# A change to a kernel

A Trainium2 kernel in raw Bass. Each change is traced through the code before it is run; then its result is given, and at the end why.

## The inputs

The reference program's inputs, by name, type and shape:

~~~text
L0_attn_a_x: float32 [4, 1024, 128]
L0_attn_a_Wk: float32 [128, 128]
L0_attn_a_Wq: float32 [128, 128]
L0_attn_a_Wv: float32 [128, 128]
L0_attn_a_Wo: float32 [128, 128]
L0_attn_a_bo: float32 [128]
L0_attn_a_kln_w: float32 [8]
L0_attn_a_kln_b: float32 [8]
L0_attn_a_qln_w: float32 [8]
L0_attn_a_qln_b: float32 [8]
L0_attn_b_ternary_factor_u: float32 [1024, 128]
L0_attn_b_ternary_factor_v: float32 [1024, 128]
L0_ffn_ln1_g: float32 [128]
L0_ffn_ln1_b: float32 [128]
L0_ffn_attn_w: float32 [128, 128]
L0_ffn_ln2_g: float32 [128]
L0_ffn_ln2_b: float32 [128]
L0_ffn_gate_w: float32 [8, 128]
L0_ffn_gate_proj: float32 [8, 512, 128]
L0_ffn_up_proj: float32 [8, 512, 128]
L0_ffn_down_proj: float32 [8, 128, 512]
~~~

## The kernel

This version passes the check below. Parts that the changes do not touch are left out, as marked.

~~~python
from contextlib import ExitStack
import concourse.bass as bass
from concourse import mybir
F32 = mybir.dt.float32
F32R = mybir.dt.float32r
BF16 = mybir.dt.bfloat16
U32 = mybir.dt.uint32
I32 = mybir.dt.int32
ALU = mybir.AluOpType
ACT = mybir.ActivationFunctionType
AX = mybir.AxisListType
P = 128
BATCH, SEQ, DIM = 4, 1024, 128
TILES = SEQ // P
ALL = BATCH * TILES
HALF = 512
# ... lines 17 to 28 left out
TOP = 2
UNROLL = 8
# ... lines 31 to 33 left out
NB = TOP * ALL + EXPERTS - 1
# ... lines 35 to 39 left out
CLEARED = range(0, NB, RING)
# ... lines 41 to 54 left out
def row_moments(dve, link, stats, mean, spread, work, tiles, spread_twice=None):
    even, odd = stats[:, 0:tiles, 1], stats[:, 0:tiles, 4]
    link(dve.tensor_tensor(mean, even, odd, ALU.add))
    link(dve.tensor_tensor(work, even, odd, ALU.subtract))
# ... lines 59 to 75 left out
    both = k["x_dev"][:, plain.start:twice.stop]
# ... lines 77 to 79 left out
    both = slice(plain.start, twice.stop)
# ... lines 81 to 97 left out
def setup_phase(nc, d, k):
    with ExitStack() as ctx, ExitStack() as phase:
        def sb(name, shape, dt=F32):
            return ctx.enter_context(nc.sbuf_tensor(name, shape, dt))
# ... lines 102 to 131 left out
        def _(sp):
            sp.dma_start(k["x"][:, 0:TILES * DIM].rearrange("p (n e) -> p n e", e=DIM),
                         d["x"][0].rearrange("(n p) e -> p n e", p=P)).then_inc(x_in, 16)
            for i, name in enumerate(("ln1_g", "ln1_b", "ln2_g", "ln2_b")):
                sp.dma_start(k["ln_cols"][:, i:i + 1], d[name].rearrange("(p a) -> p a", a=1)).then_inc(col_in, 16)
# ... lines 137 to 149 left out
        def _(act):
# ... lines 151 to 155 left out
            gains, biases = (k["ln_cols"][:, i:i + 1] for i in (2, 3))
# ... lines 157 to 159 left out
            act.copy(plain_w[:, 0:DIM], small_turned[:, 0:DIM])
            act.wait_ge(row_zero, 1)
            act.copy(constant_row[:, P - 1:P], k["ln_cols"][:, 1:2]).then_inc(row_done, 1)
            act.wait_ge(gates_full, 1)
            act.copy(gained_w[:, DIM + EXPERTS:], gate_ps[:, 0:EXPERTS])
            act.copy(k["gate_bias"][:, :], gate_ps[:, EXPERTS:2 * EXPERTS]).then_inc(gates_done, 1)
            act.wait_ge(folded_full, 1)
            act.copy(plain_w[:, DIM:DIM + EXPERTS], gate_ps[:, 2 * EXPERTS:3 * EXPERTS]).then_inc(folded_done, 1)
            act.wait_ge(folded_done, 1)
            act.activation(gained_w[:, 0:DIM + EXPERTS], plain_w[:, 0:DIM + EXPERTS], ACT.Identity, scale=k["ln_cols"][:, 0:1]).then_inc(gained_done, 1)
            act.wait_ge(weights_full, 1)
            act.copy(k["head_w"][:, :], weight_ps[:, 0:HEAD_COLS]).then_inc(copied, 1)
        @block.gpsimd
        def _(pool):
            pool.memset(k["ident"][:, :], 0.0).then_inc(ident_zero, 1)
            pool.memset(k["mask"][:, :], 0.0).then_inc(ident_zero, 1)
            pool.wait_ge(ident_zero, 2)
            pool.affine_select(out=k["ident"][:, :], in_=k["ident"][:, :], compare_op=ALU.not_equal, fill=1.0,
# ... lines 178 to 190 left out
            pool.tensor_tensor(centring[:, :], centring[:, :], k["ident"][:, :], ALU.add).then_inc(centring_done, 1)
            pool.affine_select(out=folding[:, :], in_=k["ident"][:, :], compare_op=ALU.not_equal, fill=-1.0,
# ... lines 193 to 200 left out
        def _(dve):
            dve.memset(ones_row[:, :], 1.0).then_inc(ones_done, 1)
            dve.wait_ge(ident_done, 1)
            dve.tensor_copy(k["ident16"][:, :], k["ident"][:, :]).then_inc(ident16_done, 1)
# ... lines 205 to 212 left out
            for t in range(TILES):
                dve.tensor_scalar(k["a_z"][:, t, :], k["x"][:, t * DIM:(t + 1) * DIM], k["a_mean"][:, t:t + 1], k["a_rstd"][:, t:t + 1],
                                  ALU.subtract, ALU.mult)
# ... lines 216 to 234 left out
        def _(pe):
            pe.wait_ge(ident_done, 1)
            pe.wait_ge(small_in, 32)
            pe.transpose(small_turned[:, 0:DIM], small_raw[:, 0, :], k["ident"][:, :])
            pe.transpose(small_turned[:, DIM:DIM + EXPERTS], small_raw[0:EXPERTS, 1, :],
                         k["ident"][0:EXPERTS, 0:EXPERTS]).then_inc(small_full, 1)
# ... lines 241 to 260 left out
def attention_phase(nc, d, k):
# ... lines 262 to 269 left out
    with ExitStack() as ctx, ExitStack() as phase:
        def sb(name, shape, dt=F32):
            return ctx.enter_context(nc.sbuf_tensor(name, shape, dt))
# ... lines 273 to 437 left out
        def _(sp):
# ... lines 439 to 441 left out
            def clear_sent(name):
                for n in CLEARED:
                    m = min(RING, NB - n)
# ... lines 445 to 481 left out
        def _(pe):
            def turn_tiles(u, src, tiles, *made):
                out = u.next()
                u.wait_empty(pe, *made)
                for i, t in enumerate(tiles):
                    mm = pe.transpose(out[:, i * P:(i + 1) * P], src(t), k["ident"][:, :])
# ... lines 488 to 630 left out
        def _(act):
# ... lines 632 to 640 left out
            def empty_z(u, tiles):
                src = u.next()
                u.wait_full(act)
                act.copy(zT[:, tiles[0] * P:(tiles[-1] + 1) * P], src[:, 0:len(tiles) * P]).then_inc(u.free(), 1)
            def projected(u, t):
                src = u.next()
                u.wait_full(act)
                act.copy(qk[:, t, :, :, :].rearrange("p a h s -> p (a h s)"), src[:, 0:2 * DIM])
                act.copy(v_next[:, t, :, :].rearrange("p h s -> p (h s)"), src[:, 2 * DIM:3 * DIM]).then_inc(u.free(), 1)
                return u.n
            def values(u, made):
                for n in made:
                    u.wait_emptied(act, n)
                act.copy(v1[:, :, :, 0:HD], v_next[:, :, :, :]).then_inc(v_ready, 1)
            def empty(u, dst):
                src = u.next()
                u.wait_full(act)
                act.copy(dst, src[:, :]).then_inc(u.free(), 1)
# ... lines 659 to 663 left out
            def empty_out(G):
                act.wait_ge(weighed, G + 1)
                act.copy(oT[:, :], o_acc[:, :]).then_inc(o_free, 1)
# ... lines 667 to 723 left out
        def _(pool):
# ... lines 725 to 736 left out
            def stack_keys(nb, g):
# ... lines 738 to 742 left out
                pool.tensor_tensor(ks[:, :, :, 2 * HD:3 * HD].bitcast(F32R), key, ks[:, :, :, 0:HD], ALU.subtract)
                pool.tensor_copy(ks[:, :, :, HD:2 * HD], ks[:, :, :, 0:HD]).then_inc(stack_ready, 1)
            def stack_queries(nb, g):
# ... lines 746 to 751 left out
                pool.tensor_tensor(qs[:, :, :, HD:2 * HD].bitcast(F32R), query, qs[:, :, :, 0:HD], ALU.subtract)
# ... lines 753 to 807 left out
        def _(dve):
# ... lines 809 to 818 left out
            def token_norm(link, nb):
                dve.wait_ge(dev_ready, 2 * nb)
                link(dve.reciprocal(rstd[:, :], dev[:, :]))
                for t in range(TILES):
                    ins = dve.tensor_scalar(z[:, t, :], x_tile(nb, t), mean[:, t:t + 1], rstd[:, t:t + 1], ALU.subtract, ALU.mult)
# ... lines 824 to 860 left out
            def stack_first(link):
# ... lines 862 to 866 left out
                dve.tensor_tensor(ks[:, :, :, 2 * HD:3 * HD].bitcast(F32R), key, ks[:, :, :, 0:HD], ALU.subtract)
                dve.tensor_tensor(qs[:, :, :, HD:2 * HD].bitcast(F32R), query, qs[:, :, :, 0:HD], ALU.subtract)
# ... lines 869 to 877 left out
            def shift(u, link, g, n, made):
# ... lines 879 to 884 left out
                dve.scalar_tensor_tensor(out=lo.bitcast(F32R), in0=maxima[:, mine, :, 0], scalar=-1.0, in1=hi,
                                         op0=ALU.mult, op1=ALU.subtract).then_inc(shift_ready, 1)
# ... lines 887 to 964 left out
                    u.next()
            u.next()
            group(u, link, 0, 0, False, False, True)
            before = link.n
            for b in range(BATCH - 1):
                link, u = Link(dve, link_sem, before + b * LINKS_BATCH), Units(b, UNITS_BEFORE)
                for g in (1, 2, 3):
                    group(u, link, b, g, True, True, True)
                group(u, link, b + 1, 0, True, True, True)
                assert link.n == LINKS_BATCH, link.n
            b = BATCH - 1
            link, u = Link(dve, link_sem, before + b * LINKS_BATCH), Units(b, UNITS_BEFORE)
            for g in (1, 2, 3):
                group(u, link, b, g, True, False, g < GROUPS - 1)
            dve.wait_ge(half_stats, 1)
            half_moments(dve, link, k, 0).then_inc(half_var, 1)
            for n in range(HALVES_OF):
                normalise(u, link, GROUPS - 1, n)
            dve.wait_ge(half_dev, 1)
            half_scales(dve, link, k, 0)
            u.n += HALVES_OF
            add_x(u, link, b, [add_out(u, link, b, n) for n in range(HALVES_OF)])
        phase.close()
        clear_semaphores(nc, sems)
def moe_phase(nc, d, k, name, first_time, out_dram=None, first_half=0):
    GROUPS_ALL = ALL // GTOK
    HALF_GROUPS = GROUPS_ALL // HALVES
    COLS = GTOK * DIM
    DOWNS = EXPERTS
    CHUNKS = 3 * EXPERTS
    RAWS = 12
    FACTOR_PARTS = CH * DIM // HALF
    HALF_TILES = ALL // HALVES
    FLAT = HALF_TILES * EXPERTS
# ... lines 999 to 1004 stand in the diff
    SUMS_FROM, BACK_AFTER, ADDS_FROM, ADDS_PAIR = 18, HALF_NB + 12, HALF_NB + 7, 3
    with ExitStack() as ctx, ExitStack() as phase:
        def sb(n, shape, dt=F32):
            return ctx.enter_context(nc.sbuf_tensor(f"{name}_{n}", shape, dt))
        sems = []
        def sem(n):
            sems.append(ctx.enter_context(nc.semaphore(f"{name}_{n}")))
            return sems[-1]
        def pair(n):
            return [ctx.enter_context(nc.psum_tensor(f"{name}_{n}{i}", [P, HALF], F32)) for i in range(2)]
        LAST = ALL - TILES
        mean2, work2, spread2, dev2, rstd2 = (sb(n, [P, HALF_TILES]) for n in ("mean2", "work2", "spread2", "dev2", "rstd2"))
        h = sb("h", [P, ALL * DIM])
        away2, slope, y_away = (sb(n, [P, HALF_TILES]) for n in ("away2", "slope", "y_away"))
        raw_logits = sb("raw_logits", [P, ALL, 2 * EXPERTS])
        rows = [k["rows0"], sb("rows1", [P, HALF_TILES, ROW])]
        logits, pick, other, chosen = (sb(n, [P, ALL, EXPERTS]) for n in ("logits", "pick", "other", "chosen"))
        count0, count1, place = (sb(n, [P, HALF_TILES, EXPERTS]) for n in ("count0", "count1", "place"))
        rank = sb("rank", [P, EXPERTS])
        blocks_int = sb("blocks_int", [P, EXPERTS], U32)
        parts, reach0, reach1 = (sb(n, [P, 2, EXPERTS]) for n in ("parts", "reach0", "reach1"))
        rest, jump = (sb(n, [P, EXPERTS]) for n in ("rest", "jump"))
        open_rows, firsts, half_blocks = k["open_rows"], k["firsts"], k["half_blocks"]
        kept_tallies = sb("kept_tallies", [P, 2, HALF_TILES, EXPERTS])
        beyond, places_of = sb("beyond", [P, HALF_TILES, EXPERTS]), sb("places_of", [P, TOP, HALF_TILES, EXPERTS])
        staged = sb("staged", [P, CH * DIM])
        at_block = staged[:, 0:NB * ZONES * EXPERTS].rearrange("p (n e) -> p n e", e=ZONES * EXPERTS)
        expert_sum, zone, code_of = sb("expert_sum", [P, NB]), sb("zone", [P, NB]), sb("code_of", [P, NB])
        expert_of = sb("expert_of", [1, NB], I32)
        row_of32, row_of = sb("row_of32", [P, TOP, ALL]), sb("row_of", [P, TOP, ALL], U32)
        first_at = sb("first_at", [P, ALL])
        best, second = k["best"], k["second"]
        ratio, share = k["ratio"], k["share"]
        raw = [k[n][:, i * HALF:(i + 1) * HALF] for n in ("uv", "uvT") for i in range(FACTOR_PARTS)]
        raw += [sb(f"raw{i}", [P, HALF])[:, :] for i in range(RAWS - len(raw))]
        w_hi, w_lo = ([sb(f"w_{part}{i}", [P, UNITS * P], F32R) for i in range(2)] for part in ("hi", "lo"))
# ... lines 1041 to 1048 stand in the diff
        y_rows = [sb(f"y_rows{i}", [P, DIM]) for i in range(RESULTS)]
        sent_rows, back_rows = k["sent_rows", name], k["back_rows"]
        flat_rows = [r[:, :, :].rearrange("p t e -> p (t e)") for r in rows]
        norm, normT = inner, silu
        gate, up, out = pair("gate"), pair("up"), pair("out")
        inner_turn = out
        t_turn, y_ps = (ctx.enter_context(nc.psum_tensor(f"{name}_{n}", [P, HALF], F32)) for n in ("t_turn", "y_ps"))
        tally = [t_turn, y_ps]
        raw_in = [sem(f"raw_in{i}") for i in range(RAWS)]
        weight_full, weight_hi, weight_free, down_taken = (
            sem(n) for n in ("weight_full", "weight_hi", "weight_free", "down_taken"))
        link_sem, stats_done, var_ready, dev_ready, scale_ready = (
            sem(n) for n in ("link", "stats_done", "var_ready", "dev_ready", "scale_ready"))
        last_stats, y_part, added, second_scaled, late_y_done = (
            sem(n) for n in ("last_stats", "y_part", "added", "second_scaled", "late_y_done"))
        y_done, norm_ready, turn_full, normT_ready, product_full, product_free = (
            sem(n) for n in ("y_done", "norm_ready", "turn_full", "normT_ready", "product_full", "product_free"))
        norm_kept, gap_ready, ratio_ready = (sem(n) for n in ("norm_kept", "gap_ready", "ratio_ready"))
        chosen_ready, counts_full, counts_taken, places_ready, table_ready, x_summed = (
            sem(n) for n in ("chosen_ready", "counts_full", "counts_taken", "places_ready", "table_ready", "x_summed"))
        early_ready = sem("early_ready")
        sent, scattered = (k[n, name] for n in ("sent", "scattered"))
        if not first_time:
            sems.extend(sent)
            sems.extend(scattered)
        loaded = [sem(f"loaded{i}") for i in range(UNROLL)]
        t_turned, t32_ready, goes_ready, t_hi_ready, t_lo_ready, gate_full, up_full, inner_turned, y_full, y_ready = (
            sem(n) for n in ("t_turned", "t32_ready", "goes_ready", "t_hi_ready", "t_lo_ready", "gate_full", "up_full",
                             "inner_turned", "y_full", "y_ready"))
        silu_ready, inner_ready, innerT_ready = (
            [sem(f"{n}{i}") for i in range(2)] for n in ("silu_ready", "inner_ready", "innerT_ready"))
        landed = [sem(f"landed{g}") for g in range(GROUPS_ALL)]
        first_added, token_done = sem("first_added"), sem("token_done")
        out_stored = sem("out_stored")
        weights_kept, weights_in = sem("weights_kept"), sem("weights_in")
# ... lines 1084 to 1111 left out
        def _(sp):
# ... lines 1113 to 1127 left out
            def load(n):
                sp.dma_start(t_rows[n % UNROLL][:, :], sent_rows[n * P:(n + 1) * P, :]).then_inc(loaded[n % UNROLL], 16)
# ... lines 1130 to 1133 left out
            def kept_by(n):
                return KEPT * len(prepared) * (n - UNROLL) // (NB - UNROLL)
            def bring_back(a):
                sp.wait_ge(x_summed, SUM_PARTS)
                for i, s in enumerate(scattered):
                    sp.wait_ge(s, scattered_by((HALF_NB, NB)[a], i))
# ... lines 1140 to 1149 left out
            for n in range(UNROLL):
# ... lines 1151 to 1154 left out
            for n in range(UNROLL, NB):
                if n == FULL_NB:
                    sp.wait_ge(sent[1], 16 * SENT)
                sp.wait_ge(goes_ready, n - UNROLL + 1)
# ... lines 1159 to 1164 left out
            if first_time:
                sp.wait_ge(weights_kept, 16 * KEPT * len(prepared))
                for i, s in enumerate(scattered):
                    sp.wait_ge(s, scattered_by(NB, i))
# ... lines 1169 to 1182 left out
        def _(pe):
            def turn_weight(c):
# ... lines 1185 to 1189 left out
                for j in range(BLOCKS):
                    mm = pe.transpose(out[c % 2][:, j * P:(j + 1) * P], raw[c % RAWS][:, j * P:(j + 1) * P], k["ident"][:, :])
                mm.then_inc(weight_full, 1)
            def head(a):
                def turn_group(g):
# ... lines 1195 to 1198 left out
                    for t in range(GTOK):
                        mm = pe.transpose(gate[g % 2][:, t * P:(t + 1) * P], norm[g % 2][:, t * DIM:(t + 1) * DIM], k["ident"][:, :])
# ... lines 1201 to 1203 left out
                for i, g in enumerate(mine):
# ... lines 1205 to 1208 left out
                    for j in range(PAIRS):
                        if q:
                            pe.wait_ge(product_free, PAIRS * (q - 1) + j + 1)
                        for t in range(2):
                            at = (2 * j + t) * P
                            mm = pe.matmul(up[j][:, t * HEAD_COLS:(t + 1) * HEAD_COLS], normT[g % 2][:, at:at + P], k["head_w"][:, :],
# ... lines 1215 to 1220 left out
                    pe.matmul(tally[a][:, 2 * FLAT:2 * FLAT + P], k["ones"][:, :], k["below"][:, :], start=True, stop=True)
                pe.wait_ge(chosen_ready, a + 1 - first_half)
                flat = chosen[:, tiles(a), :].rearrange("p t e -> p (t e)")
                pe.matmul(tally[a][:, 0:FLAT], k["below"][:, :], flat, start=True, stop=True)
                pe.matmul(tally[a][:, FLAT:2 * FLAT], k["ones"][:, :], flat, start=True, stop=True).then_inc(counts_full, 1)
            if not first_half:
                head(0)
            if first_time:
                for c in range(2):
                    turn_weight(c)
            if not first_half:
                count(0)
            if first_time:
                for c in range(2, DOWNS):
                    turn_weight(c)
            head(1)
            if first_time:
                pe.wait_ge(factors_in, 32)
                for i in range(FACTOR_PARTS):
                    if i < 2:
                        pe.wait_ge(weight_free, CHUNKS - DOWNS - 1 + i)
                    else:
                        pe.wait_ge(factors_kept, i - 1)
                    for j in range(HALF // DIM):
                        at = i * HALF + j * DIM
                        mm = pe.transpose(out[i % 2][:, j * P:(j + 1) * P], staged[:, at:at + DIM], k["ident"][:, :])
                    mm.then_inc(factors_turned, 1)
                count(1)
                pe.wait_ge(factors_kept, FACTOR_PARTS)
                pe.wait_ge(weight_free, CHUNKS - DOWNS)
                pe.wait_ge(down_taken, DOWNS)
                pe.wait_ge(early_ready, 1)
            else:
                count(1)
# ... lines 1255 to 1261 stand in the diff
                pe.matmul(to[:, :], t_hi[i][:, :], w_hi[w][:, cols], start=False, stop=False)
                return pe.matmul(to[:, :], t_hi[i][:, :], w_lo[w][:, cols], start=False, stop=True)
            def turn_inner(b):
                p = b % 2
                pe.wait_ge(inner_ready[p], b // 2 + 1)
                if b >= 2:
                    pe.wait_ge(innerT_ready[p], b // 2)
                for ib in range(BLOCKS):
                    mm = pe.transpose(inner_turn[p][:, ib * P:(ib + 1) * P], inner[p][:, ib * P:(ib + 1) * P], k["ident"][:, :])
                mm.then_inc(inner_turned, 1)
            def down(b, e):
                p = b % 2
                pe.wait_ge(innerT_ready[p], b // 2 + 1)
                if not b:
                    pe.wait_ge(counts_taken, 1)
                if b:
                    pe.wait_ge(y_ready, b)
                for ib in range(BLOCKS):
                    mm = pe.matmul(y_ps[:, 0:DIM], innerT[p][:, ib * P:(ib + 1) * P], w_down[:, ds(e * INTER + ib * DIM, DIM)],
                                   start=(ib == 0), stop=(ib == BLOCKS - 1))
                mm.then_inc(y_full, 1)
            def expert(b):
                if b == FULL_NB:
                    pe.wait_ge(table_ready, 1)
# ... lines 1286 to 1308 stand in the diff
                turn_inner(b)
                down(b - 1, experts.pop(b - 1))
            down(NB - 1, experts.pop(NB - 1))
        @block.scalar
        def _(act):
            def normalise(g):
                a = g // HALF_GROUPS
                twice = half_columns(a)[2].start - a * HALF_TILES
                if g - GROUPS_BEFORE >= 2:
                    act.wait_ge(turn_full, g - GROUPS_BEFORE - 1)
                for t in range(GTOK):
                    at = g * GTOK + t
                    ins = act.activation(norm[g % 2][:, t * DIM:(t + 1) * DIM], k["x"][:, at * DIM:(at + 1) * DIM], ACT.Identity,
                                         bias=k["x_away"][:, at:at + 1], scale=k["x_rstd"][:, twice + at:twice + at + 1])
                ins.then_inc(norm_ready, 1)
            def plain_rows(g):
                plain = half_columns(1)[1].start - HALF_TILES
                for t in range(g * GTOK, (g + 1) * GTOK):
                    ins = act.activation(h[:, t * DIM:(t + 1) * DIM], k["x"][:, t * DIM:(t + 1) * DIM], ACT.Identity,
                                         bias=y_away[:, t - HALF_TILES:t - HALF_TILES + 1], scale=k["x_rstd"][:, plain + t:plain + t + 1])
                ins.then_inc(late_y_done, 1)
            def keep_rows(a):
                act.wait_ge(second_scaled, a + 1 - first_half)
                for g in groups(a):
                    for t in range(GTOK):
                        at, mine = g * GTOK + t, g * GTOK + t - a * HALF_TILES
                        ins = act.activation(rows[a][:, mine, 0:DIM], h[:, at * DIM:(at + 1) * DIM], ACT.Identity,
                                             bias=away2[:, mine:mine + 1], scale=rstd2[:, mine:mine + 1])
                    ins.then_inc(norm_kept, 1)
            def weight_high(c):
                _, mat, cols = chunk(c)
                act.wait_ge(weight_full, c + 1)
                if mat == 2:
                    act.copy(w_down[:, cols], out[c % 2][:, :]).then_inc(down_taken, 1)
                else:
                    act.copy(w_hi[mat][:, cols], out[c % 2][:, :]).then_inc(weight_hi, 1)
            def head(a):
                mine = groups(a)
                if a:
                    act.wait_ge(scale_ready, 1)
                for g in mine[:2]:
                    normalise(g)
                for i, g in enumerate(mine):
                    act.wait_ge(turn_full, g - GROUPS_BEFORE + 1)
                    act.activation(normT[g % 2][:, :], gate[g % 2][:, :], ACT.Identity, bias=k["ident"][:, P - 1:P],
                                   scale=k["below"][:, P - 1:P]).then_inc(normT_ready, 1)
                    if g + 2 in mine:
                        normalise(g + 2)
                    if a:
                        plain_rows(g)
                    for c in beside(a, i):
                        weight_high(c)
                if a and first_time:
                    for i in range(FACTOR_PARTS):
                        act.wait_ge(factors_turned, i + 1)
                        act.activation(k["uvT"][:, i * HALF:(i + 1) * HALF], out[i % 2][:, :], ACT.Identity, scale=MSG_SCALE).then_inc(factors_kept, 1)
                act.wait_ge(var_ready, 1 + 2 * a - first_half)
                act.activation(dev2[:, :], spread2[:, :], ACT.Sqrt).then_inc(dev_ready, 1)
            if not first_half:
                head(0)
                keep_rows(0)
            if first_time:
                for c in range(DOWNS):
                    weight_high(c)
            act.wait_ge(var_ready, 2 - first_half)
            half_deviations(act, k, 1).then_inc(dev_ready, 1)
            head(1)
            if first_time:
                act.activation(k["uv"][:, :], staged[:, :], ACT.Identity, scale=MSG_SCALE).then_inc(factors_scaled, 1)
            keep_rows(1)
            act.wait_ge(gap_ready, 1)
# ... lines 1380 to 1399 stand in the diff
                act.activation(silu[p][:, :], gate[p][:, :], ACT.Silu).then_inc(silu_ready[p], 1)
                if b:
                    copy_turned(b - 1)
            copy_turned(NB - 1)
            if first_time:
                act.wait_ge(var_ready, 4)
                act.activation(k["x_dev"][:, tiles(0)], k["x_dev"][:, tiles(0)], ACT.Sqrt).then_inc(dev_ready, 1)
        @block.gpsimd
        def _(pool):
            def by_tile(tiles_of_x, g):
                return tiles_of_x[:, g * COLS:(g + 1) * COLS].rearrange("p (t e) -> p t e", e=DIM)
            def over_row(column):
                return column.unsqueeze(2).broadcast_to([P, GTOK, DIM])
            def centre(g):
                mine = slice(g * GTOK, (g + 1) * GTOK)
                pool.tensor_tensor(by_tile(h, g), by_tile(k["x"], g), over_row(k["x_mean"][:, mine]), ALU.subtract).then_inc(y_part, 1)
            def plain_half():
                centre(0)
                for g in range(HALF_GROUPS):
                    if g + 1 < HALF_GROUPS:
                        centre(g + 1)
                    plain = half_columns(0)[1].start + g * GTOK
                    pool.wait_ge(y_part, g + 1)
                    pool.tensor_tensor(by_tile(h, g), by_tile(h, g), over_row(k["x_rstd"][:, plain:plain + GTOK]), ALU.mult).then_inc(y_done, 1)
            def send(a, j):
                t, n = j // TOP, j % TOP
                to = k["early_rows"][:, n, t:t + 1] if first_half and not a else row_of[:, n, a * HALF_TILES + t:a * HALF_TILES + t + 1]
                pool.indirect_dma_start(sent_rows[:, :], bass.IndirectOffsetOnAxis(ap=to, axis=0),
                                        rows[a][:, t, :], None).then_inc(sent[a], 16)
            def scatter(n):
                pool.wait_ge(y_ready, n + 1)
                pool.indirect_dma_start(back_rows[:, :], bass.IndirectOffsetOnAxis(ap=goes_to[n % GOES][:, :], axis=0),
                                        y_rows[n % RESULTS][:, :], None).then_inc(scattered[n % RESULTS], 16)
            if first_half:
                for j in range(EARLY_SENDS, SENT):
# ... lines 1435 to 1445 left out
            for n in range(NB):
# ... lines 1447 to 1457 left out
        def _(dve):
# ... lines 1459 to 1469 left out
            def weight_low(c):
                e, mat, cols = chunk(c)
                dve.wait_ge(weight_hi, c - DOWNS + 1)
                dve.tensor_tensor(w_lo[mat][:, cols], out[c % 2][:, :], w_hi[mat][:, cols].bitcast(F32), ALU.subtract).then_inc(weight_free, 1)
            def head(a):
                for i, g in enumerate(groups(a)):
# ... lines 1476 to 1479 left out
                    for j in range(PAIRS):
# ... lines 1481 to 1483 left out
                        product = up[j][:, 0:2 * HEAD_COLS].rearrange("p (t e) -> p t e", e=HEAD_COLS)
# ... lines 1485 to 1558 left out
            def blocks_of(a, counts):
# ... lines 1560 to 1565 left out
                link(dve.tensor_tensor(place[:, :, :], counts[:, :, :], tile_counts, ALU.subtract))
# ... lines 1567 to 1581 left out
            def placed(a, upto):
                fulls = parts[:, 0, :]
                if a:
                    dve.tensor_tensor(place[:, :, :], place[:, :, :], over_tiles(open_rows[:, :]), ALU.add)
                    link(dve.scalar_tensor_tensor(out=firsts[:, 2, :], in0=upto, scalar=half_blocks[:, 0:1], in1=fulls, op0=ALU.add, op1=ALU.subtract))
                    dve.tensor_scalar(beyond[:, :, :], place[:, :, :], float(P), None, ALU.is_ge)
                    link(dve.scalar_tensor_tensor(out=jump[:, :], in0=firsts[:, 2, :], scalar=-1.0, in1=firsts[:, 1, :], op0=ALU.add, op1=ALU.subtract))
                else:
                    flat_parts = parts[:, :, :].rearrange("p n e -> p (n e)")
                    link(dve.tensor_tensor(firsts[:, 0:2, :].rearrange("p n e -> p (n e)"), upto, flat_parts, ALU.subtract))
                    dve.scalar_tensor_tensor(out=beyond[:, :, :], in0=over_tiles(fulls), scalar=float(P), in1=place[:, :, :], op0=ALU.mult, op1=ALU.is_le)
                    link(dve.tensor_tensor(jump[:, :], firsts[:, 1, :], upto[:, 0:EXPERTS], ALU.subtract))
# ... lines 1594 to 1609 left out
            def early_table():
                bounds = [P, FULL_NB, EXPERTS]
                link(dve.tensor_copy(k["numbers"][:, :], tally[0][:, 2 * FLAT:2 * FLAT + NB]))
# ... lines 1613 to 1617 left out
            def table_sums():
                made = slice(FULL_NB, NB)
                bounds = [P, NB - made.start, ZONES * EXPERTS]
# ... lines 1621 to 1623 left out
                starts = firsts[:, :, :].rearrange("p n e -> p (n e)").unsqueeze(1).broadcast_to(bounds)
                link(dve.tensor_tensor(at_block[:, made, :], numbers.unsqueeze(2).broadcast_to(bounds), starts, ALU.is_ge))
                link(dve.tensor_reduce(expert_sum[:, made], at_block[:, made, :], AX.X, ALU.add))
            def table_codes():
                made = slice(FULL_NB, NB)
                for _ in range(ZONES - 1):
                    link(dve.tensor_scalar(zone[:, made], expert_sum[:, made], float(EXPERTS), -float(EXPERTS), ALU.is_gt, ALU.mult))
                    link(dve.tensor_tensor(expert_sum[:, made], expert_sum[:, made], zone[:, made], ALU.add))
                dve.tensor_scalar(code_of[:, made], expert_sum[:, made], -1.0, float(EXPERTS + 1), ALU.mult, ALU.add)
                dve.tensor_scalar(expert_of[:, made], expert_sum[0:1, made], -1.0, None, ALU.add).then_inc(table_ready, 1)
            def shares():
                dve.wait_ge(table_ready, 1)
                dve.wait_ge(ratio_ready, 1)
                link(dve.tensor_scalar(share[:, :], ratio[:, :], 1.0, None, ALU.add))
                link(dve.reciprocal(share[:, :], share[:, :]))
                link(dve.tensor_tensor(ratio[:, :], ratio[:, :], share[:, :], ALU.mult))
            for a in range(first_half, HALVES):
                dve.tensor_copy(rows[a][:, :, DIM], k["sent_to"][:, tiles(a)])
            if first_half:
                late_sums()
                late_moments()
            else:
                head(0)
                choose(0)
                late_sums()
                dve.wait_ge(counts_full, 1)
                upto = blocks_of(0, scan(0))
                placed(0, upto)
                rows_placed(0)
                late_moments()
                carry(upto)
                early_table()
            late_scales()
            head(1)
# ... lines 1658 to 1674 stand in the diff
                if before >= 0:
                    dve.wait_ge(scattered[before % RESULTS], 16 * (before // RESULTS + 1))
                dve.tensor_copy(y_rows[b % RESULTS][:, :], y_ps[:, 0:DIM]).then_inc(y_ready, 1)
            def add_choice(a, at, t, n):
                xs = k["x"][:, ds(t * DIM, DIM)]
                if n:
                    dve.wait_ge(first_added, t + 1)
                g, t_in = divmod(at, GTOK)
                dve.scalar_tensor_tensor(out=xs, in0=landing(a, g)[:, ds((TOP * t_in + n) * DIM, DIM)], scalar=(share, ratio)[n][:, ds(t, 1)],
                                         in1=xs, op0=ALU.mult, op1=ALU.add).then_inc((first_added, token_done)[n], 1)
            def token_stats(t):
                dve.wait_ge(token_done, t + 1)
                stats_of(k["x"], t)
            def add_beside(n):
                pair, place_in = divmod(n, ADDS_PAIR)
                t = 2 * pair
                if place_in == 0:
                    if t % GTOK == 0:
                        dve.wait_ge(landed[t // GTOK], 16)
                    add_choice(0, t, t, 0)
                    add_choice(0, t + 1, t + 1, 0)
                else:
                    add_choice(0, t + place_in - 1, t + place_in - 1, 1)
                    if first_time and t + place_in >= 2:
# ... lines 1699 to 1709 stand in the diff
                    dve.wait_ge(inner_turned, b - 1)
                dve.tensor_tensor(inner[p][:, :], silu[p][:, :], up[p][:, :], ALU.mult).then_inc(inner_ready[p], 1)
                if b >= 2:
                    result(b - 2)
                if b == 0:
                    upto = blocks_of(1, counts)
                if b == 1:
                    placed(1, upto)
                    rows_placed(1)
                if b == 3:
                    table_sums()
                if b == 4:
                    table_codes()
                if b == 5:
                    shares()
                if ADDS_FROM <= b < ADDS_FROM + ADDS_PAIR * HALF_TILES // 2:
                    add_beside(b - ADDS_FROM)
            for b in (NB - 2, NB - 1):
                result(b)
            if first_time:
                dve.wait_ge(token_done, HALF_TILES)
                link(stats_of(k["x"], HALF_TILES - 1))
                row_moments(dve, link, k["stats"][:, tiles(0), :], k["x_mean"][:, tiles(0)], k["x_dev"][:, tiles(0)], k["x_work"][:, :],
                            HALF_TILES).then_inc(var_ready, 1)
                dve.wait_ge(dev_ready, 4)
                dve.reciprocal(k["x_rstd"][:, tiles(0)], k["x_dev"][:, tiles(0)])
            if not first_time:
                for g in groups(1):
                    dve.wait_ge(landed[g], 16)
                    for n in range(TOP):
                        for t in range(g * GTOK, (g + 1) * GTOK):
                            add_choice(1, t - HALF_TILES, t, n)
        phase.close()
        clear_semaphores(nc, sems, not first_time)
def message_phase(nc, k):
# ... lines 1745 to 1761 left out
    with ExitStack() as ctx, ExitStack() as phase:
        def sb(n, shape, dt=F32):
            return ctx.enter_context(nc.sbuf_tensor(f"m_{n}", shape, dt))
# ... lines 1765 to 1768 left out
        def ps(n, width):
            return ctx.enter_context(nc.psum_tensor(f"m_{n}", [P, width], F32))
# ... lines 1771 to 1872 left out
        def _(sp):
# ... lines 1874 to 1895 left out
            for i, s in enumerate(scattered):
                sp.wait_ge(s, scattered_by(NB, i))
# ... lines 1898 to 1916 left out
        def _(pe):
            def turn_z(b):
                for i in range(2):
# ... lines 1920 to 1922 left out
                    for t in range(4):
                        mm = pe.transpose(unit[i][:, t * P:(t + 1) * P], z[:, 4 * i + t, :], k["ident"][:, :])
# ... lines 1925 to 1936 left out
            def head_turn(m, i):
                pe.wait_ge(uv_taken, 2 * m + 1)
                pe.wait_ge(head_normed, i + 1)
                for j in range(STEPS[i][1] - STEPS[i][0]):
                    mm = pe.transpose(unit[0][:, j * P:(j + 1) * P], head_norm[:, j * DIM:(j + 1) * DIM], k["ident"][:, :])
# ... lines 1942 to 1955 left out
            def by_token(m):
                pe.wait_ge(uv_taken, 2 * m + 2)
                for t in range(TILES):
                    for a in range(2):
                        rows = slice(a * RANK, (a + 1) * RANK)
                        to, part = unit[a][:, t * RANK:(t + 1) * RANK], tile_of(uv32[rows, :], t)
                        if t:
                            mm = pe.transpose(to, part, k["ident"][rows, rows])
                        else:
                            mm = pe.matmul(to, part, k["ident"][rows, rows], start=True, stop=True)
# ... lines 1966 to 2028 left out
            def turn_message(b):
                pe.wait_ge(msg_added, 2 * (b + 1) * CH)
                for i in range(2):
                    if b + 1 < BATCH:
                        pe.wait_ge(uv_taken, 2 * ((b + 1) * CH + 2) + i + 1)
                    for t in range(4):
                        mm = pe.transpose(unit[i][:, t * P:(t + 1) * P], msgT[:, (4 * i + t) * P:(4 * i + t + 1) * P], k["ident"][:, :])
# ... lines 2036 to 2086 left out
        def _(act):
# ... lines 2088 to 2091 left out
            def high_z(b):
                for i in range(2):
                    act.wait_ge(z_full, 2 * b + i + 1)
                    act.copy(permuted(zT_hi[:, :], i), natural(unit[i][:, :])).then_inc(zT_high, 1)
            def empty_factors(m, p):
                if not first(m):
                    act.wait_ge(lo_ready, m)
                for i in range(2):
                    cols = slice(i * HALF, (i + 1) * HALF)
                    act.wait_ge(uv_full, 2 * m + i + 1)
                    act.copy(uv32[:, cols], unit[i][:, :])
                    act.copy(own_hi[p][:, cols], unit[i][:, :]).then_inc(uv_taken, 1)
            def empty_tokens(m, p):
                for i in range(2):
                    act.wait_ge(tok_full, 2 * m + i + 1)
                    act.copy(tok[p][:, i, :, :].rearrange("p t r -> p (t r)"), unit[i][:, :]).then_inc(tok_taken, 1)
            def swap_high(m, p):
                act.wait_ge(uv_taken, 2 * m + 2)
                act.copy(swap_hi[p][0:RANK, :], uv32[RANK:P, :])
                act.copy(swap_hi[p][RANK:P, HALF:SEQ], uv32[0:RANK, HALF:SEQ]).then_inc(high_swapped, 1)
# ... lines 2112 to 2118 left out
            def high_targets(n):
# ... lines 2120 to 2122 left out
                act.copy(v2T_hi[:, :], v2_ps[:, :]).then_inc(v2_high, 1)
            def high_sources(n, g):
                act.wait_ge(p1_done, 2 * n + g + 1)
                cols = slice(g * 2 * P, (g + 1) * 2 * P)
                act.copy(v1T_hi[:, cols], v1_ps[:, cols]).then_inc(v1_high, 1)
# ... lines 2128 to 2136 left out
            def head_turned_rows(i):
# ... lines 2138 to 2141 left out
                act.activation(head_normT[:, cols], unit[0][:, cols], ACT.Identity, bias=k["ident"][:, P - 1:P],
# ... lines 2143 to 2188 left out
            for i, j in LAST_BY_ACT:
                ins = act.copy(sigT[1][j * STACK:(j + 1) * STACK, i, :, :, :], turned[1][i * STACK:(i + 1) * STACK, j, :, :, :])
# ... lines 2191 to 2195 left out
        def _(pool):
            def low_factors(m, p):
                pool.wait_ge(uv_taken, 2 * m + 2)
                pool.tensor_tensor(own_lo[p][:, :], uv32[:, :], own_hi[p][:, :].bitcast(F32), ALU.subtract).then_inc(lo_ready, 1)
            def message_weights(n, c):
# ... lines 2201 to 2209 left out
                for i, src in enumerate(sides):
                    ins = pool.tensor_tensor(fin_lo[:, i, :], src, fin_hi[:, i, :].bitcast(F32), ALU.subtract)
# ... lines 2212 to 2216 left out
            def plain_rows(g):
# ... lines 2218 to 2220 left out
                pool.tensor_tensor(own, xs, over_row(k["x_mean"][:, mine]), ALU.subtract).then_inc(plain_part, 1)
# ... lines 2222 to 2250 left out
        def _(dve):
# ... lines 2252 to 2276 left out
            def normalise(b):
# ... lines 2278 to 2282 left out
                for t in range(TILES):
                    n = b * TILES + t
                    ins = dve.tensor_scalar(z[:, t, :], k["x"][:, n * DIM:(n + 1) * DIM], means[:, n:n + 1], rstds[:, n:n + 1],
                                            ALU.subtract, ALU.mult)
                    if t % 4 == 3:
                        ins.then_inc(z_ready, 1)
            def low_z(b):
                for i in range(2):
                    dve.wait_ge(zT_high, 2 * b + i + 1)
                    dve.tensor_tensor(permuted(zT_lo[:, :], i), natural(unit[i][:, :]), permuted(zT_hi[:, :].bitcast(F32), i),
                                      ALU.subtract).then_inc(zT_ready, 1)
            def weights(m, c, p):
# ... lines 2295 to 2299 left out
                dve.tensor_tensor(w_lo[p][:, :], src, w_hi[p][:, :].bitcast(F32), ALU.subtract).then_inc(w_ready, 1)
            def turn(n, j, s):
# ... lines 2302 to 2306 left out
            def empty_targets(n):
                dve.wait_ge(v2_high, n + 1)
                dve.tensor_tensor(v2T_lo[:, :], v2_ps[:, :], v2T_hi[:, :].bitcast(F32), ALU.subtract).then_inc(v2_taken, 1)
            def empty_sources(n, g):
                dve.wait_ge(v1_high, 2 * n + g + 1)
                cols = slice(g * 2 * P, (g + 1) * 2 * P)
                dve.tensor_tensor(v1T_lo[:, cols], v1_ps[:, cols], v1T_hi[:, cols].bitcast(F32), ALU.subtract).then_inc(v1_taken, 1)
# ... lines 2314 to 2393 left out
            def route_blocks(upto_tile):
                rows_of = upto_tile[:, EARLY - 1, :]
                dve.tensor_copy(blocks_int[:, :], rows_of)
                link(dve.tensor_tensor(place, upto_tile, tile_counts, ALU.subtract))
# ... lines 2398 to 2403 left out
            def route_firsts():
# ... lines 2405 to 2412 left out
                link(dve.tensor_tensor(firsts[:, 0:2, :].rearrange("p n e -> p (n e)"), upto, flat_parts, ALU.subtract))
# ... lines 2414 to 2416 left out
                link(dve.tensor_tensor(jump[:, :], firsts[:, 1, :], upto[:, 0:EXPERTS], ALU.subtract))
# ... lines 2418 to 2440 left out
            def body(b, c, n, p):
                taken = taken_step(b, c)
                turn(n, 0, 0)
                if not first(n):
                    empty_targets(n - 1)
                turn(n, 0, 1)
# ... lines 2447 to 2459 left out
                for s in range(2):
                    turn(n, 1, s)
# ... lines 2462 to 2465 left out
                for s in range(2):
                    turn(n, 2, s)
# ... lines 2468 to 2500 left out
                for s in range(2):
                    turn(n, 3, s)
# ... lines 2503 to 2518 left out
def hybrid_kernel(nc, d, out):
# ... lines 2520 to 2525 left out
    for name in ("f1", "f2"):
        k["sent_rows", name] = nc.dram_tensor(f"{name}_sent_rows", (NB * P, ROW), F32, kind="Internal").ap()
    with ExitStack() as whole:
# ... lines 2529 to 2531 left out
        allocate(whole, k, {"x": ([P, ALL * DIM], F32),
                            "stats": ([P, ALL, 6], F32),
                            "ident": ([P, P], F32), "ln_cols": ([P, 4], F32),
# ... lines 2535 to 2551 left out
        allocate(whole, k, {"uv": ([P, CH * DIM], F32), "uvT": ([P, CH * P], F32),
# ... lines 2553 to 2555 left out
                            "firsts": ([P, ZONES, EXPERTS], F32), "numbers": ([P, NB], F32),
# ... lines 2557 to 2583 left out
~~~

## The check

Each version is built for the chip and then run in the instruction-level simulator with its race detector on. The run must end, and the outputs must be finite and agree with the reference within bounds. A version can fail by a data race, a semaphore race, a deadlock, NaN or inf, wrong values, a read of memory that it has not written, or a refusal by the build. The simulator fills memory that was never written with NaN and refuses most reads of bytes that still belong to an earlier tile. The race detector takes semaphore waits and drains, with what follows from them, as order. Queue order serves between TensorE's matmuls and transposes, except in the row-tile case below; on another engine it does not order a compute instruction's write after an earlier compute instruction's read, whatever the distance. It also counts as data races, when nothing orders them, two engines on one PSUM bank and 32-partition quadrant, reads included; two matmuls from different row tiles of one tiling mode into one bank and quadrant; and two Pool instructions in which different Q7 cores both read or both write the same 16 partitions, the cores being counted from each operand's start partition. A wait on an engine's compute instruction covers its earlier compute instructions. Most reads of SBUF or PSUM bytes last written under another tensor's name are refused, padding included.

## Change 1, to the kernel above

~~~diff
--- before.py
+++ after.py
@@ -999,6 +999,7 @@
     SENT = TOP * HALF_TILES
     LEAD, SENDS_EACH = 8, 2
     PAIRS = GTOK // 2
+    AHEAD, TURNS = 2, 3
     GROUPS_BEFORE = first_half * HALF_GROUPS
     SUM_COLS = ALL * DIM // (2 * GROUPS_ALL)
     SUM_PARTS = 2 * (GROUPS_ALL - GROUPS_BEFORE)
@@ -1041,8 +1042,8 @@
         w_down = sb("w_down", [P, UNITS * DIM])
         t_rows = [sb(f"t_rows{i}", [P, ROW]) for i in range(UNROLL)]
         goes_to = [sb(f"goes_to{i}", [P, 1], U32) for i in range(GOES)]
-        t32 = [sb(f"t32{i}", [P, P]) for i in range(2)]
-        t_hi, t_lo = ([sb(f"{n}{i}", [P, P], F32R) for i in range(2)] for n in ("t_hi", "t_lo"))
+        t32 = [sb(f"t32{i}", [P, P]) for i in range(TURNS)]
+        t_hi, t_lo = ([sb(f"{n}{i}", [P, P], F32R) for i in range(TURNS)] for n in ("t_hi", "t_lo"))
         silu = [sb(f"silu{i}", [P, HALF]) for i in range(2)]
         inner = [sb(f"inner{i}", [P, HALF]) for i in range(2)]
         innerT = [sb(f"innerT{i}", [P, HALF]) for i in range(2)]
@@ -1255,7 +1256,9 @@
                 pe.wait_ge(weights_in, 16 * PIECES * len(prepared))
             def turn_rows(b):
                 pe.wait_ge(loaded[b % UNROLL], 16 * (b // UNROLL + 1))
-                pe.transpose(t_turn[:, 0:P], t_rows[b % UNROLL][:, 0:DIM], k["ident"][:, :]).then_inc(t_turned, 1)
+                if b >= 2:
+                    pe.wait_ge(t32_ready, b - 1)
+                pe.transpose(t_turn[:, (b % 2) * P:(b % 2 + 1) * P], t_rows[b % UNROLL][:, 0:DIM], k["ident"][:, :]).then_inc(t_turned, 1)
             def products(to, w, e, i):
                 cols = ds(e * INTER, INTER)
                 pe.matmul(to[:, :], t_lo[i][:, :], w_hi[w][:, cols], start=True, stop=False)
@@ -1286,23 +1289,23 @@
                 src = k["early_expert"] if b < FULL_NB else expert_of
                 return pe.value_load(src[0:1, b:b + 1], min_val=0, max_val=EXPERTS - 1)
             experts = {0: expert(0)}
-            turn_rows(0)
+            for b in range(AHEAD):
+                turn_rows(b)
             for b in range(NB):
                 p, e = b % 2, experts[b]
                 if b >= 2:
                     turn_inner(b - 2)
                 if b >= 3:
                     down(b - 3, experts.pop(b - 3))
-                if b + 1 < NB:
-                    pe.wait_ge(t32_ready, b + 1)
-                    turn_rows(b + 1)
+                if b + AHEAD < NB:
+                    turn_rows(b + AHEAD)
                 pe.wait_ge(t_lo_ready, b + 1)
                 if b >= 2:
                     pe.wait_ge(silu_ready[p], b // 2)
-                products(gate[p], 0, e, p).then_inc(gate_full, 1)
+                products(gate[p], 0, e, b % TURNS).then_inc(gate_full, 1)
                 if b >= 2:
                     pe.wait_ge(inner_ready[p], b // 2)
-                products(up[p], 1, e, p).then_inc(up_full, 1)
+                products(up[p], 1, e, b % TURNS).then_inc(up_full, 1)
                 if b + 1 < NB:
                     experts[b + 1] = expert(b + 1)
             for b in (NB - 2, NB - 1):
@@ -1380,20 +1383,21 @@
             act.activation(ratio[:, :], second[:, :], ACT.Exp).then_inc(ratio_ready, 1)
             def high_rows(b):
                 act.wait_ge(t32_ready, b + 1)
-                if b >= 2:
-                    act.wait_ge(up_full, b - 1)
-                act.copy(t_hi[b % 2][:, :], t32[b % 2][:, :]).then_inc(t_hi_ready, 1)
+                if b >= TURNS:
+                    act.wait_ge(up_full, b - TURNS + 1)
+                act.copy(t_hi[b % TURNS][:, :], t32[b % TURNS][:, :]).then_inc(t_hi_ready, 1)
             def copy_turned(b):
                 p = b % 2
                 act.wait_ge(inner_turned, b + 1)
                 if b >= 2:
                     act.wait_ge(y_full, b - 1)
                 act.copy(innerT[p][:, :], inner_turn[p][:, :]).then_inc(innerT_ready[p], 1)
-            high_rows(0)
+            for b in range(AHEAD):
+                high_rows(b)
             for b in range(NB):
                 p = b % 2
-                if b + 1 < NB:
-                    high_rows(b + 1)
+                if b + AHEAD < NB:
+                    high_rows(b + AHEAD)
                 act.wait_ge(gate_full, b + 1)
                 if b >= 2:
                     act.wait_ge(inner_ready[p], b // 2)
@@ -1658,17 +1662,17 @@
             choose(1)
             dve.tensor_tensor(second[:, :], second[:, :], best[:, :], ALU.subtract).then_inc(gap_ready, 1)
             def rows_in(b):
-                p, slot = b % 2, b % UNROLL
+                turn, slot = b % TURNS, b % UNROLL
                 dve.wait_ge(t_turned, b + 1)
-                if b >= 2:
-                    dve.wait_ge(t_lo_ready, b - 1)
-                dve.tensor_scalar(t32[p][:, :], t_turn[:, 0:P], k["ln_cols"][:, 2:3], k["ln_cols"][:, 3:4],
+                if b >= TURNS:
+                    dve.wait_ge(t_lo_ready, b - TURNS + 1)
+                dve.tensor_scalar(t32[turn][:, :], t_turn[:, (b % 2) * P:(b % 2 + 1) * P], k["ln_cols"][:, 2:3], k["ln_cols"][:, 3:4],
                                   ALU.mult, ALU.add).then_inc(t32_ready, 1)
                 codes = k["early_code"] if b < FULL_NB else code_of
                 dve.scalar_tensor_tensor(out=goes_to[b % GOES][:, :], in0=t_rows[slot][:, DIM + 1:DIM + 2], scalar=codes[:, b:b + 1],
                                          in1=t_rows[slot][:, DIM:DIM + 1], op0=ALU.not_equal, op1=ALU.add).then_inc(goes_ready, 1)
                 dve.wait_ge(t_hi_ready, b + 1)
-                dve.tensor_tensor(t_lo[p][:, :], t32[p][:, :], t_hi[p][:, :].bitcast(F32), ALU.subtract).then_inc(t_lo_ready, 1)
+                dve.tensor_tensor(t_lo[turn][:, :], t32[turn][:, :], t_hi[turn][:, :].bitcast(F32), ALU.subtract).then_inc(t_lo_ready, 1)
             def result(b):
                 dve.wait_ge(y_full, b + 1)
                 before = b - (RESULTS if b < FULL_NB else RING)
@@ -1699,11 +1703,12 @@
                         token_stats(t + place_in - 2)
             take_counts(1)
             counts = scan(1)
-            rows_in(0)
+            for b in range(AHEAD):
+                rows_in(b)
             for b in range(NB):
                 p = b % 2
-                if b + 1 < NB:
-                    rows_in(b + 1)
+                if b + AHEAD < NB:
+                    rows_in(b + AHEAD)
                 dve.wait_ge(silu_ready[p], b // 2 + 1)
                 dve.wait_ge(up_full, b + 1)
                 if b >= 2:
~~~

### Trace

1. The diff, hunk by hunk.
- Constants: adds `AHEAD, TURNS = 2, 3`.
- Buffers: `t32`, `t_hi`, `t_lo` go from 2 to 3 SBUF tiles of `[P, P]`.
- `turn_rows` (PE): gains `wait_ge(t32_ready, b - 1)` for `b >= 2`; the transpose writes `t_turn[:, (b % 2) * P:(b % 2 + 1) * P]` instead of `t_turn[:, 0:P]`.
- PE loop: the prologue turns blocks 0 and 1; trip b turns `b + 2`; `pe.wait_ge(t32_ready, b + 1)` is removed; `products` reads slot `b % TURNS`.
- ACT: `high_rows` uses slot `b % 3` and waits `up_full >= b - 2`; prologue of two; trip b runs `high_rows(b + 2)`.
- DVE `rows_in`: slot `b % 3`, waits `t_lo_ready >= b - 2`, reads the `b % 2` columns of `t_turn`.
- DVE loop: prologue of two; trip b runs `rows_in(b + 2)`.

2. Space and operands. Three new tiles of 128 × 4 B add 1536 B per partition. The total cannot be formed, since several allocations are left out. No PSUM tensor is added. The new PE output is fp32 in PSUM, and DVE reads one PSUM tensor with two fp32 pointer scalars; both are legal. `t322` is first written by DVE in `rows_in(2)`, `t_hi2` by ACT in `high_rows(2)`, `t_lo2` by DVE, each before its readers' waits can pass.

3. Geometry of `t_turn`. It is declared `nc.psum_tensor(f"{name}_{n}", [P, HALF], F32)`: 512 × 4 B = 2048 B per partition, one bank. Even blocks use columns 0:128 (bytes 0 to 511), odd blocks columns 128:256 (bytes 512 to 1023). Both ranges lie in that bank and span all 128 partitions, so all four quadrants. The Trainium skill's page "PSUM — Partial Sum Buffer" states that two engines on one bank and quadrant at once collide even at different addresses, and that the guard goes by bank and quadrant. The check counts that pairing as a data race.

4. How the old code guarded the bank. PE ran `pe.wait_ge(t32_ready, b + 1)` before `turn_rows(b + 1)`. `t32_ready` is raised by the DVE `tensor_scalar` that reads `t_turn`; value b + 1 means the read of block b has finished. Each transpose therefore followed the read of the block just before it, and the bank alternated strictly between PE and DVE.

5. The new prologue by hand. PE: `turn_rows(0)` waits `loaded[0] >= 16`, writes columns 0:128, raises `t_turned` to 1. `turn_rows(1)` waits `loaded[1] >= 16`; `b >= 2` is false, so no wait on `t32_ready` is issued; it writes columns 128:256 and raises `t_turned` to 2. DVE: `rows_in(0)` waits `t_turned >= 1` and reads `t_turn[:, 0:128]`. Does anything order the PE write of block 1 against the DVE read of block 0?
- Write before read would need DVE to have waited for `t_turned >= 2` or a later PE increment. Its wait is for 1. The earlier DVE waits (`take_counts(1)`, whose body is left out) can concern only PE work ahead of the prologue, or PE work that itself needs `t_lo_ready` from `rows_in(0)`.
- Read before write would need PE to learn of `t32_ready >= 1`. Its only wait between the two transposes is `loaded[1]`, from SP's `load(1)`. The body of `for n in range(UNROLL):` is left out. The printed later loop waits `goes_ready >= n - UNROLL + 1` only for `n >= 8`, so the first eight loads are not shown to follow `rows_in(0)`.

The two accesses are unordered on one bank and the same quadrants.

6. The steady trips, which do not rest on the unseen load loop. Trip 0 runs `turn_rows(2)`, waiting `t32_ready >= 1`: the read of block 0 is done, so the bytes of columns 0:128 are free. The read of block 1 raises `t32_ready` to 2 and is not awaited. Trip 10 runs `turn_rows(12)` with `t32_ready >= 11`, covering the read of block 10, not of block 11. Could another PE wait cover it? Before `turn_rows(12)` PE has waited `t_lo_ready >= 10` (trip 9), `inner_ready[1] >= 4` (block 7), and in trip 10 `inner_ready[0] >= 5` (block 8) and `y_ready >= 7`. Block 8's `inner` is written in DVE trip 8, after `rows_in(10)`. `y_ready >= 7` is `result(6)`, also DVE trip 8. `innerT_ready` for block 7 comes from ACT trip 8, after `high_rows(10)`, which knows `t32_ready >= 11`. `loaded[4] >= 32` follows `goes_ready >= 5`. `rows_in(11)` sits in DVE trip 9, beyond all of these. In the other direction `rows_in(11)` waits `t_turned >= 12`, while the transpose of block 12 raises 13. The last, `turn_rows(NB - 1)`, waits `t32_ready >= NB - 2` and leaves the read of block NB − 2 open likewise. The bank conflict recurs on every block.

7. SBUF slot reuse.
- `t32[b % 3]` is rewritten after `t_lo_ready >= b - 2`, the subtract of block b − 3, which itself waited `t_hi_ready >= b - 2`; both readers are covered. For b = 3 the wait is 1, block 0, slot 0.
- `t_hi[b % 3]` is rewritten after `up_full >= b - 2`, the last matmul of block b − 3's products. DVE's read of the old `t_hi` is covered through `t32_ready >= b + 1`, which followed `t_lo_ready >= b - 2`.
- `t_lo[b % 3]` is rewritten after `t_hi_ready >= b + 1`, which carries ACT's `up_full` wait.

All three reuses hold.

8. Deadlock among the printed waits. PE trip b needs `t32_ready >= b + 1`, raised in DVE trip b − 2 or the prologue. DVE `rows_in(b + 2)` needs `t_turned >= b + 3` from PE trip b and `t_hi_ready >= b + 3` from ACT trip b. ACT `high_rows(b + 2)` needs `up_full >= b`, from PE trip b − 1. PE trip b, ahead of the turn, needs `inner_ready` of block b − 2 (DVE trip b − 2), `innerT_ready` of block b − 3 (ACT trip b − 2) and `y_ready >= b - 3` (DVE trip b − 2). Every wait points to an earlier trip or an earlier place in the same trip; no cycle forms.

9. Earlier reads of tables. `rows_in(b)` reads `code_of` from `b = FULL_NB`, now in DVE trip `FULL_NB - 2`, against `table_codes()` in trip 4 and the `table_ready` wait in trip 5. `goes_to[b % GOES]` is now written one trip earlier against Pool's `scatter`. `FULL_NB` and `GOES` are left out, so neither is settled. The new columns 128:256 overlap `tally[0]`, last used by DVE's `early_table()` before `head(1)`; the PE waits ahead of the prologue are partly left out.

10. Weighing. The SBUF rotation is sound and the waits form no cycle. The fault that follows from printed lines is the `t_turn` bank: the PE transpose of block b and the DVE read of block b − 1 share one bank and all quadrants with no semaphore path between them, on every schedule, from blocks 1 and 0 onward. The open points of step 9 are only possible; a refusal for space is unlikely at 1536 B. The forecast is a data race reported as a PSUM bank conflict on `t_turn`.

Verdict before the run: it fails with a data race (chance of passing: 4 in 100).

### Result

The version failed with a data race.

~~~text
PsumBankConflict: PSUM bank conflict (core 0): DVE READ(f1_t_turn) and the earlier PE WRITE(f1_t_turn) both use PSUM bank 6, partitions 0-31, and nothing orders them: the earlier instruction is PE instruction #3505 and engine DVE is only synchronized with PE instructions through #3504.
Prior Instruction I-10210 :  PE Matmult wait:S[f1_loaded1]>=16 out=[dt.float32@f1_t_turn_set+128:[[512, 128], [1, 128]]] in=[dt.float32@ident_set:[[128, 128], [1, 128]], dt.float32@f1_t_rows1_set:[[130, 128], [1, 128]]] start_tensor_calc=True stop_tensor_calc=True is_transpose=True tile_size=(128, 128) tile_position=(0, 0)  update:S[f1_t_turned]++1
Current Instruction I-16487 : DVE TensorScalarPtr wait:S[f1_t_turned]>=1 out=[dt.float32@f1_t320_set:[[128, 128], [1, 128]]] in=[dt.float32@f1_t_turn_set:[[512, 128], [1, 128]], dt.float32@ln_cols_set+2:[[4, 128], [1, 1]], dt.float32@ln_cols_set+3:[[4, 128], [1, 1]]] op0=AluOpType.mult reverse0=False op1=AluOpType.add reverse1=False apply_transpose=False is_tensor_scalar_addr=False is_scalar_tensor_tensor=False is_tensor_tensor_scan=False negate_second_output=False  update:S[f1_t32_ready]++1
~~~

## Trying a fix

Step 5 found this: PE #3505, waiting only on `f1_loaded1`, is `turn_rows(1)`; DVE I-16487, waiting for `f1_t_turned` 1 and synchronized through #3504, is `rows_in(0)`, on bank 6. Step 6's later trips need the same cure: each transpose awaits the preceding block's read.

~~~diff
--- before.py
+++ after.py
@@ -1257,6 +1257,6 @@
             def turn_rows(b):
                 pe.wait_ge(loaded[b % UNROLL], 16 * (b // UNROLL + 1))
-                if b >= 2:
-                    pe.wait_ge(t32_ready, b - 1)
+                if b:
+                    pe.wait_ge(t32_ready, b)
                 pe.transpose(t_turn[:, (b % 2) * P:(b % 2 + 1) * P], t_rows[b % UNROLL][:, 0:DIM], k["ident"][:, :]).then_inc(t_turned, 1)
             def products(to, w, e, i):
~~~

`t32_ready >= b` means block b - 1 has been read, so PE and DVE alternate on the bank from block 1 to the last. No cycle forms: PE trip b then awaits `rows_in(b + 1)`, at the head of DVE trip b - 1. Run-ahead and three slots stay. The remaining risk is `goes_to`, written a trip earlier: its margin against the scatters depends on `GOES` and `RESULTS`, both left out. A pass is likelier than not. Chance of passing: 75 in 100.

The patched version passed the check.

The run confirms that with `if b: pe.wait_ge(t32_ready, b)` no conflict on `t_turn` and no deadlock is left, and that the earlier `goes_to` writes pass; it was not run on a chip. This cures the fault and keeps the run-ahead of two and the three slots. It gives up the overlap of a transpose with the preceding block's read, so the two column ranges no longer serve a purpose.

## Why change 1 failed

The rule is in the Trainium skill's page "PSUM — Partial Sum Buffer": two engines on one bank and 32-partition quadrant need an order, even at different addresses. Before the change, `pe.wait_ge(t32_ready, b + 1)` ahead of `turn_rows(b + 1)` supplied it. On a chip, accesses that overlap in time raise `PSUM_COLLISION`, status 1004, and the colliding read mostly gets wrong data.

The trace in hindsight. The forecast was right. Steps 3 and 5 decided it and named the reported pair; step 6's counts hold on recount, though its later trips were not reached by the failing run.

Step 8 is false in "Every wait points to an earlier trip or an earlier place in the same trip": `copy_turned(b - 1)` in ACT trip b waits `inner_turned >= b`, and `result(b - 2)` in DVE trip b waits `y_full >= b - 1`, both raised in PE trip b + 1, or after the PE loop for the last b. No cycle follows from them.

Step 5 rested partly on the left-out load loop; the message confirms no order. Step 9 rested on left-out constants: the patched version keeps the earlier `code_of` and `goes_to` accesses and the third SBUF slots, so these pass in the simulator.

To carry over. When a change double-buffers a PSUM tensor by column ranges and loosens a wait by one block, check whether the ranges share a 2 KiB bank and quadrant. If they do, each access by one engine still needs an order against another engine's accesses to either range, reads included, and in the prologue too.
